# A change to a kernel

A Trainium2 kernel in Tile for eight cores. Each change is traced through the code before it is run; then its result is given, and at the end why.

## The inputs

From the reference program:

~~~python
kernel_name = 'mk_adj_resnorm_d4_adj_r2_ca4e2f'
~~~

The reference program's inputs, by name, type and shape, before any split over the cores:

~~~text
x: bfloat16 [1354, 256]
adj: bfloat16 [1354, 1354]
L0_gnn_weight: bfloat16 [256, 256]
L1_gnn_W_sa: bfloat16 [256, 256]
L1_gnn_a_sa: bfloat16 [1, 512]
L1_gnn_W_gcnb: bfloat16 [256, 256]
L1_gnn_b_gcnb: bfloat16 [256]
L1_gnn_Wa: bfloat16 [1, 512]
L1_gnn_ba: bfloat16 [1]
L1_gnn_Wb: bfloat16 [1, 512]
L1_gnn_bb: bfloat16 [1]
L2_gnn_W: bfloat16 [256, 256]
L2_gnn_b: bfloat16 [256]
L3_gnn_W_stack: bfloat16 [2, 256, 512]
~~~

## The kernel

This version passes the check below.

~~~python
import numpy as np
import concourse.bass as bass
from concourse import mybir
from concourse.masks import make_identity
A = mybir.AluOpType
F = mybir.ActivationFunctionType
BF = mybir.dt.bfloat16
F32 = mybir.dt.float32
X = mybir.AxisListType.X
ET = mybir.EngineType
NK = 11
PB = 42
KB = 112
L = 128 + PB
TAIL = 1242
BIG = 1e30
EPS = 1e-5
COL = [128 * k for k in range(8)] + [1024, 1136, TAIL]
KP = [128] * 8 + [KB] * 3
TILES = ((0, 128), (1, PB))
BANKS = ((0, 3), (3, 6), (6, 8), (8, 11))
def input_shard_spec():
    return {}
def kernel(tc, ins, outs):
    nc = tc.nc
    V, S, G, PE, SP = nc.vector, nc.scalar, nc.gpsimd, nc.tensor, nc.sync
    x, adj, out = ins["x"], ins["adj"], outs[0]
    pid = SP.partition_id()
    vtab = np.ones((8, PB, 1), np.float32)
    for c in range(8):
        for r in range(14):
            if 14 * c + r < 6:
                vtab[c, 28 + r, 0] = 0.0
    vt_dram = nc.inline_tensor(vtab, name="own_valid")
    from contextlib import ExitStack
    with ExitStack() as es:
        cst = es.enter_context(tc.sbuf_pool(name="cst", bufs=1))
        wk = es.enter_context(tc.sbuf_pool(name="wk", bufs=2))
        psd = es.enter_context(tc.psum_pool(name="psd", bufs=1))
        pss = es.enter_context(tc.psum_pool(name="pss", bufs=7))
        def ct(shape, dt, name):
            return cst.tile(shape, dt, name=name)
        def ps(bf=False):
            if bf:
                return pss.tile([128, 1024], BF, name="ps")
            return pss.tile([128, 512], F32, name="ps")
        XA, XB, XTA, XTB = {}, {}, {}, {}
        for n in (1, 2):
            XA[n] = ct([128, 2, 8, 128], BF, f"xga{n}")
        for n in (3, 4, 5):
            XA[n] = ct([128, 8, 256], BF, f"xga{n}")
        for n in (1, 2, 3, 4, 5):
            XB[n] = ct([KB, 3, 256], BF, f"xgb{n}")
        for n in (3, 4):
            XTA[n] = ct([128, 2, 8, 128], BF, f"xtga{n}")
            XTB[n] = ct([128, 2, 3, KB], BF, f"xtgb{n}")
        srgA = ct([128, 8, 2], F32, "srgA")
        srgB = ct([KB, 3, 2], F32, "srgB")
        cdA = ct([128, 8], F32, "cdA")
        cdB = ct([PB, 8], F32, "cdB")
        shared = [t[:] for d in (XA, XB, XTA, XTB) for t in d.values()] + [srgA[:], srgB[:], cdA[:], cdB[:]]
        cc = es.enter_context(tc.collective(replica_groups=[list(range(8))], shared_outs=shared, sems=24))
        es.enter_context(tc.manual_schedule(engines={ET.PE, ET.Activation, ET.DVE, ET.Pool, ET.SP}))
        sems = iter(cc.sems)
        def bcast(dst, src, pat, rearrange=False):
            s = next(sems)
            kw = {"rearrange": pat} if rearrange else {"repeat": pat}
            inc = cc.remote_dma_broadcast_einops(dst, src, remote_sem=s, sizes={"r": 14} if "r)" in pat else None, **kw)
            cc.wait_inc(s, inc, acquire=[dst])
        w0 = ct([128, 2, 256], BF, "w0")
        xa = ct([128, NK, 256], BF, "xa")
        ar = ct([128, 1354], BF, "ar")
        br = ct([PB, 1354], BF, "br")
        x0 = ct([128, 2, 256], BF, "x0")
        adjv = adj[1024:1248, :].rearrange("(k c r) n -> c k r n", c=8, r=14)
        adjt = adj[TAIL:1354, :].rearrange("(c r) n -> c r n", r=14)
        xv = x[1024:1248, :].rearrange("(k c r) n -> c k r n", c=8, r=14)
        xt = x[TAIL:1354, :].rearrange("(c r) n -> c r n", r=14)
        wsa = ct([128, 2, 256], BF, "wsa")
        abc = ct([128, 512], BF, "abc")
        S.preload_act_table_set("exp_and_others")
        S.dma_start(out=w0[:], in_=ins["L0_gnn_weight"].rearrange("(h p) f -> p h f", p=128))
        S.dma_start(out=xa[:, 0:4, :], in_=x[0:512, :].rearrange("(k p) f -> p k f", p=128))
        SP.dma_start(out=ar[:, 0:768], in_=adj[bass.ds(pid * 128, 128), 0:768])
        SP.dma_start(out=br[0:28, :], in_=adjv[bass.ds(pid, 1), :, :, :])
        SP.dma_start(out=br[28:42, :], in_=adjt[bass.ds(pid, 1), :, :])
        SP.dma_start(out=ar[:, 768:1354], in_=adj[bass.ds(pid * 128, 128), 768:1354])
        SP.dma_start(out=xa[:, 4:8, :], in_=x[512:1024, :].rearrange("(k p) f -> p k f", p=128))
        SP.dma_start(out=xa[0:KB, 8:10, :], in_=x[1024:1248, :].rearrange("(k p) f -> p k f", p=KB))
        SP.dma_start(out=xa[0:KB, 10, :], in_=x[TAIL:1354, :])
        SP.dma_start(out=wsa[:], in_=ins["L1_gnn_W_sa"].rearrange("(h p) f -> p h f", p=128))
        SP.dma_start(out=abc[:], in_=ins["L1_gnn_a_sa"][:, :].broadcast_to([128, 512]))
        SP.dma_start(out=x0[:, 0, :], in_=x[bass.ds(pid * 128, 128), :])
        SP.dma_start(out=x0[0:28, 1, :], in_=xv[bass.ds(pid, 1), :, :, :])
        SP.dma_start(out=x0[28:42, 1, :], in_=xt[bass.ds(pid, 1), :, :])
        ownv = ct([PB, 1], F32, "ownv")
        SP.dma_start(out=ownv[:], in_=vt_dram[bass.ds(pid, 1), :, :])
        zer = ct([128, 512], BF, "zer")
        V.memset(zer[:], 0.0)
        ident = ct([128, 128], BF, "ident")
        make_identity(nc, ident[:])
        adjT = ct([128, NK, L], BF, "adjT")
        V.memset(adjT[96:128, 8:11, :], 0.0)
        onesb = ct([128, 128], BF, "onesb")
        V.memset(onesb[:], 1.0)
        vones = ct([128, 128], BF, "vones")
        V.memset(vones[:], 1.0)
        V.memset(vones[0:6, :], 0.0)
        epsc = ct([128, 1], F32, "epsc")
        V.memset(epsc[:], EPS)
        mhalf = ct([128, 1], F32, "mhalf")
        V.memset(mhalf[:], -0.5)
        srs = ct([128, 2], F32, "srs")
        V.memset(srs[:, 0:1], 1.0)
        V.memset(srs[:, 1:2], -0.01)
        rcd = ct([128, 2], F32, "rcd")
        w3 = ct([128, 2, 2, 512], BF, "w3")
        SP.dma_start(out=w3[:], in_=ins["L3_gnn_W_stack"].rearrange("l (h p) f -> p l h f", p=128))
        wb = ct([128, 2, 258], BF, "wb")
        SP.dma_start(out=wb[:, :, 0:256], in_=ins["L1_gnn_W_gcnb"].rearrange("(h p) f -> p h f", p=128))
        wab = ct([128, 4, 2], BF, "wab")
        SP.dma_start(out=wab[:, :, 0:1], in_=ins["L1_gnn_Wa"].rearrange("o (q p) -> p q o", p=128))
        SP.dma_start(out=wab[:, :, 1:2], in_=ins["L1_gnn_Wb"].rearrange("o (q p) -> p q o", p=128))
        bias1 = ct([128, 258], BF, "bias1")
        G.memset(bias1[:], 0.0)
        SP.dma_start(out=bias1[0:1, 0:256], in_=ins["L1_gnn_b_gcnb"][:].unsqueeze(0))
        SP.dma_start(out=bias1[0:1, 256:257], in_=ins["L1_gnn_ba"][:].unsqueeze(0))
        SP.dma_start(out=bias1[0:1, 257:258], in_=ins["L1_gnn_bb"][:].unsqueeze(0))
        w2 = ct([128, 2, 256], BF, "w2")
        SP.dma_start(out=w2[:], in_=ins["L2_gnn_W"].rearrange("(h p) f -> p h f", p=128))
        b2 = ct([128, 256], BF, "b2")
        SP.dma_start(out=b2[:], in_=ins["L2_gnn_b"][:].unsqueeze(0).broadcast_to([128, 256]))
        onef = ct([1, 1], F32, "onef")
        V.memset(onef[:], 1.0)
        arm = ct([128, 1354], BF, "arm")
        brm = ct([PB, 1354], BF, "brm")
        bigm = ct([128, NK, L], BF, "bigm")
        maskT = ct([128, NK, L], BF, "maskT")
        dg = ct([128, 2, 128], BF, "dg")
        V.memset(dg[:, 1, 0:PB], 0.0)
        dummy = psd.tile([128, 512], F32, name="dummy")
        def fill(n, N=512):
            for _ in range(n):
                PE.matmul(dummy[:, 0:N], lhsT=zer[:, 0:128], rhs=zer[:, 0:N], start=True, stop=True, skip_group_check=True)
        fill(7)
        ba = ct([128, NK, 256], BF, "ba")
        V.tensor_scalar(out=ba[:, 0:4, :], in0=xa[:, 0:4, :], scalar1=0.0, scalar2=None, op0=A.is_gt)
        V.tensor_scalar(out=brm[:], in0=br[:], scalar1=0.0, scalar2=None, op0=A.not_equal)
        V.tensor_scalar(out=arm[:], in0=ar[:], scalar1=0.0, scalar2=None, op0=A.not_equal)
        sw = ct([128, 2, 256], BF, "sw")
        S.activation(sw[:], w0[:], F.Sign)
        bwT = ct([128, 2, 256], BF, "bwT")
        pt = ps(True)
        for h in range(2):
            for q in range(2):
                PE.transpose(pt[:, h * 256 + q * 128:h * 256 + q * 128 + 128], sw[:, q, h * 128:h * 128 + 128], ident[:])
        S.copy(bwT[:].rearrange("p h f -> p (h f)"), pt[:, 0:512])
        fill(2)
        for gi, (k0, k1) in enumerate(BANKS):
            pt = ps(True)
            Pk = KP[k0]
            for k in range(k0, k1):
                o = (k - k0) * L
                PE.transpose(pt[0:Pk, o:o + 128], ar[:, COL[k]:COL[k] + Pk], ident[:])
            for k in range(k0, k1):
                o = (k - k0) * L
                PE.transpose(pt[0:Pk, o + 128:o + L], br[:, COL[k]:COL[k] + Pk], ident[0:PB, 0:PB])
            dst = adjT[0:Pk, k0:k1, :].rearrange("p k i -> p (k i)")
            n = (k1 - k0) * L
            if gi % 2 == 0:
                V.tensor_copy(dst, pt[0:Pk, 0:n])
            else:
                S.copy(dst, pt[0:Pk, 0:n])
        V.memset(adjT[0:6, 10, :], 0.0)
        V.tensor_scalar(out=ba[:, 4:8, :], in0=xa[:, 4:8, :], scalar1=0.0, scalar2=None, op0=A.is_gt)
        V.tensor_scalar(out=ba[0:KB, 8:11, :], in0=xa[0:KB, 8:11, :], scalar1=0.0, scalar2=None, op0=A.is_gt)
        def aggmm(pt, h, k, lhs, mat):
            PE.matmul(pt[h][:, 0:L], lhsT=lhs, rhs=mat[0:KP[k], k, :],
                      start=(k == 0), stop=(k == NK - 1), skip_group_check=True)
        def pair():
            return ps(), ps()
        def evac2(pt, name):
            st = wk.tile([128, L], BF, name=name + "0"), wk.tile([128, L], BF, name=name + "1")
            V.tensor_copy(st[0][:], pt[0][:, 0:L])
            S.copy(st[1][:], pt[1][:, 0:L])
            return st
        def dense(st, t, w_of, n, extra=None):
            P = TILES[t][1]
            pt = ps()
            for h in range(2):
                PE.matmul(pt[0:P, 0:n], lhsT=st[h][:, 128 * t:128 * t + P], rhs=w_of(h),
                          start=(h == 0), stop=(h == 1 and extra is None), skip_group_check=True)
            if extra is not None:
                extra(pt, P, t)
            return pt
        def wt(shape, dt, name):
            return wk.tile(shape, dt, name=name)
        def ln_stats(y, t, P):
            st = wt([128, 6], F32, f"bst{t}")
            mv = wt([128, 2], F32, f"bmv{t}")
            V.bn_stats(st[0:P], y)
            return st, mv
        def ln_aggr(st, mv, t, P, pool):
            rs = wt([128, 1], F32, f"brs{t}")
            V.bn_aggr(mv[0:P], st[0:P])
            if pool:
                V.tensor_scalar(out=mv[0:P, 1:2], in0=mv[0:P, 1:2], scalar1=EPS, scalar2=None, op0=A.add)
                G.tensor_tensor(out=rs[0:P], in0=mv[0:P, 1:2], in1=mhalf[0:P], op=A.pow)
            else:
                S.activation(rs[0:P], mv[0:P, 1:2], F.Ln, bias=epsc[0:P])
                S.activation(rs[0:P], rs[0:P], F.Exp, scale=-0.5)
            return rs
        def ln_apply(y, mv, rs, P, dst):
            V.tensor_scalar(out=dst, in0=y, scalar1=mv[0:P, 0:1], scalar2=rs[0:P], op0=A.subtract, op1=A.mult)
        def tv(T, t, h):
            P = TILES[t][1]
            return T[:, 256 * t + h * P:256 * t + (h + 1) * P]
        def pe_T(xs, t):
            P = TILES[t][1]
            pt = ps(True)
            for h in range(2):
                PE.transpose(pt[:, h * P:h * P + P], xs[0:P, t, h * 128:h * 128 + 128], ident[0:P, 0:P])
            return pt
        M = ct([128, 2, 2, 256], BF, "M")
        def m_T(l):
            wT = wt([128, 4, 256], BF, "wT")
            for g in range(2):
                pt = ps(True)
                for q in range(2):
                    for h in range(2):
                        PE.transpose(pt[:, q * 256 + h * 128:q * 256 + h * 128 + 128],
                                     w3[:, l, h, (2 * g + q) * 128:(2 * g + q) * 128 + 128], ident[:])
                dst = wT[:, 2 * g:2 * g + 2, :].rearrange("p a b -> p (a b)")
                S.copy(dst, pt[:, 0:512])
            return wT
        def m_mm(l, wT):
            pt = ps()
            for h in range(2):
                for q in range(2):
                    PE.matmul(pt[:, h * 256:h * 256 + 256], lhsT=wT[:, q, h * 128:h * 128 + 128], rhs=wT[:, 2 + q, :],
                              start=(h == 0 and q == 0), stop=(q == 1), skip_group_check=True)
            S.copy(M[:, l].rearrange("p a b -> p (a b)"), pt[:])
        wlr = ct([128, 2, 2], F32, "wlr")
        junk = ct([128, 256], F32, "junk")
        wlb = ct([128, 2, 128], BF, "wlb")
        wrb = ct([128, 2, 128], BF, "wrb")
        p0 = pair()
        for k in range(NK):
            for h in range(2):
                aggmm(p0, h, k, ba[0:KP[k], k, h * 128:h * 128 + 128], adjT)
        def wvec(s):
            for h in range(2):
                V.tensor_tensor_reduce(out=junk[:], in0=wsa[:, h, :], in1=abc[:, s * 256:s * 256 + 256],
                                       op0=A.mult, op1=A.add, scale=1.0, scalar=0.0, accum_out=wlr[:, h, s:s + 1])
        wvec(1)
        for h in range(2):
            V.tensor_scalar(out=wrb[:, h, :], in0=ident[:], scalar1=wlr[:, h, 1:2], scalar2=None, op0=A.mult)
        ownvb = ct([PB, 1], BF, "ownvb")
        V.tensor_copy(ownvb[:], ownv[:])
        pwr = ps()
        for h in range(2):
            PE.matmul(pwr[:, h * 128:h * 128 + 128], lhsT=onesb[:], rhs=wrb[:, h, :], start=(h == 0), stop=True, skip_group_check=True)
        wrr = ct([128, 256], F32, "wrr")
        t0 = evac2(p0, "aggs")
        wvec(0)
        fill(1)
        po = [dense(t0, t, lambda h: bwT[:, h, :], 256) for t in range(2)]
        S.copy(wrr[:], pwr[:, 0:256])
        wT0 = m_T(0)
        fill(3)
        pC = ps()
        for k in range(NK):
            PE.matmul(pC[0:KP[k], k:k + 1], lhsT=arm[:, COL[k]:COL[k] + KP[k]], rhs=onesb[:, 0:1], start=(k == 0), stop=False, skip_group_check=True)
        for k in range(NK):
            PE.matmul(pC[0:KP[k], k:k + 1], lhsT=brm[:, COL[k]:COL[k] + KP[k]], rhs=ownvb[:], start=False, stop=True, skip_group_check=True)
        cds = ct([128, NK], F32, "cds")
        x1 = ct([128, 2, 256], BF, "x1")
        x1T = ct([128, 340], BF, "x1T")
        sro = ct([128, 2, 2], F32, "sro")
        srr = ct([128, 2], F32, "srr")
        y = [wt([128, 256], F32, f"y{t}") for t in range(2)]
        def y_l0(t, P):
            V.scalar_tensor_tensor(out=y[t][0:P], in0=po[t][0:P, 0:256], scalar=0.0, in1=x0[0:P, t, :], op0=A.max, op1=A.add)
        def sr(t, P):
            V.tensor_tensor_reduce(out=junk[0:P], in0=x1[0:P, t, :], in1=wrr[0:P], op0=A.mult, op1=A.add,
                                   scale=1.0, scalar=0.0, accum_out=srr[0:P, t:t + 1])
            V.tensor_scalar(out=sro[0:P, t, :], in0=srs[0:P], scalar1=srr[0:P, t:t + 1], scalar2=None, op0=A.mult)
        y_l0(0, 128)
        stA, mvA = ln_stats(y[0][:], 0, 128)
        rsA = ln_aggr(stA, mvA, 0, 128, True)
        y_l0(1, PB)
        ln_apply(y[0][:], mvA, rsA, 128, x1[:, 0, :])
        bcast(XA[1][:, 0], x1[:, 0, 0:128], "R p f -> S p R f")
        bcast(XA[1][:, 1], x1[:, 0, 128:256], "R p f -> S p R f")
        stB, mvB = ln_stats(y[1][0:PB], 1, PB)
        rsB = ln_aggr(stB, mvB, 1, PB, True)
        pt = pe_T(x1, 0)
        S.copy(x1T[:, 0:256], pt[:, 0:256])
        for h in range(2):
            V.tensor_scalar(out=wlb[:, h, :], in0=onesb[:], scalar1=wlr[:, h, 0:1], scalar2=None, op0=A.mult)
        ln_apply(y[1][0:PB], mvB, rsB, PB, x1[0:PB, 1, :])
        fill(2)
        pt = pe_T(x1, 1)
        S.copy(x1T[:, 256:340], pt[:, 0:84])
        sr(0, 128)
        bcast(srgA[:], sro[:, 0, :], "R p f -> S p R f")
        bcast(XB[1][:], x1[0:PB, 1, :], "R (k r) f -> S (R r) k f")
        V.tensor_scalar(out=bigm[:], in0=adjT[:], scalar1=0.0, scalar2=BIG, op0=A.is_equal, op1=A.mult)
        slb = ct([128, L], F32, "slb")
        psl = ps()
        for h in range(2):
            for t, P in TILES:
                PE.matmul(psl[:, 128 * t:128 * t + P], lhsT=wlb[:, h, :], rhs=tv(x1T, t, h), start=(h == 0 and t == 0), stop=(h == 1), skip_group_check=True)
        S.copy(slb[:], psl[:, 0:L])
        eg = ct([1, L], F32, "eg")
        fill(1)
        def x1k(k, h):
            return XA[1][:, h, k, :] if k < 8 else XB[1][:, k - 8, h * 128:h * 128 + 128]
        pT = pair()
        pU = pair()
        pR = ps()
        for h in range(2):
            for k in range(8):
                aggmm(pT, h, k, x1k(k, h), adjT)
        for h in range(2):
            for k in range(8, NK):
                aggmm(pT, h, k, x1k(k, h), adjT)
        eT = ct([128, NK, L], BF, "eT")
        def extra1(pt, P, t):
            for h in range(2):
                PE.matmul(pt[0:P, 256:258], lhsT=tv(x1T, t, h), rhs=wab[:, 2 + h, :], start=False, stop=False, skip_group_check=True)
            PE.matmul(pt[0:P, 0:258], lhsT=onesb[:, 0:P], rhs=bias1[:], start=False, stop=True, skip_group_check=True)
        for k in range(NK):
            K = KP[k]
            u = wk.tile([128, L], F32, name="u", bufs=4)
            sg = srgA[:, k, :] if k < 8 else srgB[:, k - 8, :]
            V.scalar_tensor_tensor(out=u[0:K], in0=slb[0:K], scalar=sg[:, 0:1], in1=bigm[0:K, k, :], op0=A.add, op1=A.max)
            S.activation(eT[0:K, k, :], u[0:K], F.Exp, bias=sg[:, 1:2], scale=-0.99)
            if k == 1:
                sr(1, PB)
                bcast(srgB[:], sro[0:PB, 1, :], "R (k r) f -> S (R r) k f")
            if k == 3:
                V.tensor_copy(cds[:, 0:8], pC[:, 0:8])
                V.tensor_copy(cds[0:KB, 8:11], pC[0:KB, 8:11])
                bcast(cdA[:], cds[:, 0:8], "R p S -> S p R", rearrange=True)
                bcast(cdB[:], cds[0:KB, 8:11], "R (S r) k -> S (k r) R", rearrange=True)
            PE.matmul(pR[:, 0:L], lhsT=onesb[0:K, :], rhs=eT[0:K, k, :], start=(k == 0), stop=(k == NK - 1), skip_group_check=True)
            for kk in ([k - 1] if k > 0 else []) + ([k] if k == NK - 1 else []):
                for h in range(2):
                    aggmm(pU, h, kk, x1k(kk, h), eT)
        V.tensor_copy(wb[:, :, 256:258], wab[:, 0:2, :])
        S.activation(eg[:], slb[0:1, :], F.Exp, scale=0.01)
        Ts = evac2(pT, "aggs")
        pBt = [dense(Ts, t, lambda h: wb[:, h, :], 258, extra1) for t in range(2)]
        V.tensor_scalar(out=maskT[:], in0=adjT[:], scalar1=0.0, scalar2=None, op0=A.not_equal)
        Rrow = ct([1, L], F32, "Rrow")
        V.scalar_tensor_tensor(out=Rrow[:], in0=eg[:], scalar=EPS, in1=pR[0:1, 0:L], op0=A.mult, op1=A.add)
        Us = evac2(pU, "aggs2")
        def row_to_cols(pt, row, c0):
            for t, P in TILES:
                PE.matmul(pt[0:P, c0 + t:c0 + t + 1], lhsT=row[0:1, 128 * t:128 * t + P], rhs=onef[:], start=(c0 == 0 and t == 0), stop=True, skip_group_check=True)
        pRc = ps()
        row_to_cols(pRc, Rrow, 0)
        pAt = [dense(Us, t, lambda h: wsa[:, h, :], 256) for t in range(2)]
        th, cab, zb, rr = {}, {}, {}, {}
        for t, P in TILES:
            th[t] = wt([128, 2], F32, f"th{t}")
            cab[t] = wt([128, 2], F32, f"cab{t}")
            zb[t] = wt([128, 256], F32, f"zb{t}")
            rr[t] = wt([128, 1], F32, f"rr{t}")
            S.activation(th[t][0:P], pBt[t][0:P, 256:258], F.Tanh, scale=0.5)
        for t, P in TILES:
            V.tensor_scalar(out=cab[t][0:P, 1:2], in0=th[t][0:P, 1:2], scalar1=1.0, scalar2=None, op0=A.add)
        for t, P in TILES:
            V.reciprocal(rr[t][0:P], pRc[0:P, t:t + 1])
        for t, P in TILES:
            V.scalar_tensor_tensor(out=cab[t][0:P, 0:1], in0=th[t][0:P, 0:1], scalar=1.0, in1=rr[t][0:P], op0=A.add, op1=A.mult)
            S.activation(zb[t][0:P], pBt[t][0:P, 0:256], F.Copy, scale=cab[t][0:P, 1:2])
        x2 = ct([128, 2, 256], BF, "x2")
        pDr = ps()
        for k in range(NK):
            PE.matmul(pDr[:, 0:L], lhsT=onesb[0:KP[k], :], rhs=maskT[0:KP[k], k, :], start=(k == 0), stop=(k == NK - 1), skip_group_check=True)
        Drow = ct([1, L], F32, "Drow")
        pD = ps()
        y = [wt([128, 256], F32, f"y{t}") for t in range(2)]
        tz = [wt([128, 256], F32, f"tz{t}") for t in range(2)]
        def z_l1(t, P):
            V.scalar_tensor_tensor(out=zb[t][0:P], in0=pAt[t][0:P, 0:256], scalar=cab[t][0:P, 0:1], in1=zb[t][0:P], op0=A.mult, op1=A.add)
            S.activation(tz[t][0:P], zb[t][0:P], F.Tanh, scale=0.25)
        def y_l1(t, P):
            V.scalar_tensor_tensor(out=y[t][0:P], in0=tz[t][0:P], scalar=0.5, in1=x1[0:P, t, :], op0=A.mult, op1=A.add)
        z_l1(0, 128)
        z_l1(1, PB)
        S.copy(Drow[:], pDr[0:1, 0:L])
        row_to_cols(pD, Drow, 0)
        wT1 = m_T(1)
        m_mm(0, wT0)
        fill(1)
        m_mm(1, wT1)
        S.preload_act_table_set("natural_log_exp_and_others")
        fill(2)
        y_l1(0, 128)
        stA, mvA = ln_stats(y[0][:], 0, 128)
        rsA = ln_aggr(stA, mvA, 0, 128, True)
        y_l1(1, PB)
        ln_apply(y[0][:], mvA, rsA, 128, x2[:, 0, :])
        for h in range(2):
            bcast(XA[2][:, h], x2[:, 0, h * 128:h * 128 + 128], "R p f -> S p R f")
        stB, mvB = ln_stats(y[1][0:PB], 1, PB)
        rsB = ln_aggr(stB, mvB, 1, PB, True)
        ln_apply(y[1][0:PB], mvB, rsB, PB, x2[0:PB, 1, :])
        bcast(XB[2][:], x2[0:PB, 1, :], "R (k r) f -> S (R r) k f")
        def x2k(k, h):
            return XA[2][:, h, k, :] if k < 8 else XB[2][:, k - 8, h * 128:h * 128 + 128]
        V.tensor_reduce(out=rcd[:, 0:1], in_=cdA[:], axis=X, op=A.add)
        V.tensor_reduce(out=rcd[0:PB, 1:2], in_=cdB[:], axis=X, op=A.add)
        V.reciprocal(rcd[:, 0:1], rcd[:, 0:1])
        V.reciprocal(rcd[0:PB, 1:2], rcd[0:PB, 1:2])
        base = ct([128, 2, 256], F32, "base")
        for t, P in TILES:
            dd = wt([128, 1], F32, f"dd{t}")
            V.tensor_tensor(out=dd[0:P], in0=rcd[0:P, t:t + 1], in1=pD[0:P, t:t + 1], op=A.mult)
            V.scalar_tensor_tensor(out=base[0:P, t, :], in0=b2[0:P], scalar=dd[0:P], in1=x2[0:P, t, :], op0=A.mult, op1=A.add)
        pY = pair()
        for h in range(2):
            for k in range(8):
                aggmm(pY, h, k, x2k(k, h), maskT)
        for h in range(2):
            for k in range(8, NK):
                aggmm(pY, h, k, x2k(k, h), maskT)
        Ys = evac2(pY, "aggs")
        po = [dense(Ys, t, lambda h: w2[:, h, :], 256) for t in range(2)]
        fill(7)
        x3 = ct([128, 2, 256], BF, "x3")
        x3T = ct([128, 340], BF, "x3T")
        y = [wt([128, 256], F32, f"y{t}") for t in range(2)]
        def y_l2(t, P):
            V.scalar_tensor_tensor(out=y[t][0:P], in0=po[t][0:P, 0:256], scalar=rcd[0:P, t:t + 1], in1=base[0:P, t, :], op0=A.mult, op1=A.add)
        def emit_T(n, xs, xT, t):
            pt = pe_T(xs, t)
            if t == 0:
                S.copy(xT[:, 0:128], pt[:, 0:128])
                bcast(XTA[n][:, 0], xT[:, 0:128], "R p i -> S p R i")
                S.copy(xT[:, 128:256], pt[:, 128:256])
                bcast(XTA[n][:, 1], xT[:, 128:256], "R p i -> S p R i")
            else:
                S.copy(xT[:, 256:340], pt[:, 0:84])
                bcast(XTB[n][:], xT[:, 256:340].rearrange("p (h i) -> p h i", h=2), "R p h (k r) -> S p h k (R r)")
        def emit_N(n, xs):
            bcast(XA[n][:], xs[:, 0, :], "R p f -> S p R f")
            bcast(XB[n][:], xs[0:PB, 1, :], "R (k r) f -> S (R r) k f")
        y_l2(0, 128)
        stA, mvA = ln_stats(y[0][:], 0, 128)
        rsA = ln_aggr(stA, mvA, 0, 128, False)
        y_l2(1, PB)
        ln_apply(y[0][:], mvA, rsA, 128, x3[:, 0, :])
        emit_T(3, x3, x3T, 0)
        stB, mvB = ln_stats(y[1][0:PB], 1, PB)
        rsB = ln_aggr(stB, mvB, 1, PB, False)
        ln_apply(y[1][0:PB], mvB, rsB, PB, x3[0:PB, 1, :])
        fill(2)
        emit_T(3, x3, x3T, 1)
        emit_N(3, x3)
        def gat(l, n, xs, xsT, between, emit):
            pq = pair()
            for g in range(2):
                for h in range(2):
                    for t, P in TILES:
                        PE.matmul(pq[g][:, 128 * t:128 * t + P], lhsT=M[:, l, h, g * 128:g * 128 + 128], rhs=tv(xsT, t, h),
                                  start=(h == 0 and t == 0), stop=(h == 1), skip_group_check=True)
            qT = evac2(pq, "qT")
            between()
            sc = [ps() for _ in range(4)]
            def score(k, h):
                b = next(i for i, (k0, k1) in enumerate(BANKS) if k0 <= k < k1)
                o = (k - BANKS[b][0]) * L
                lhs = XTA[n][:, h, k, :] if k < 8 else XTB[n][:, h, k - 8, :]
                PE.matmul(sc[b][0:KP[k], o:o + L], lhsT=lhs, rhs=qT[h][:],
                          start=(h == 0 and k == BANKS[b][0]), stop=False, skip_group_check=True)
            for h in range(2):
                for k in range(8):
                    score(k, h)
            for h in range(2):
                for k in range(8, NK):
                    score(k, h)
            c1 = wt([128, 3 * L], BF, "c1")
            mp = wt([128, L], BF, "mp")
            m2 = wt([128, L], BF, "m2")
            m3 = wt([128, L], BF, "m3")
            def rmax(dst, b, K):
                w = (BANKS[b][1] - BANKS[b][0]) * L
                V.tensor_reduce(out=dst[0:K], in_=sc[b][0:K, 0:w].rearrange("p (k i) -> p i k", i=L), axis=X, op=A.max)
            def tmax(o, a, b):
                V.tensor_tensor(out=o, in0=a, in1=b, op=A.max)
            rmax(mp, 0, 128)
            S.copy(c1[:], sc[1][:, 0:3 * L])
            rmax(m2, 2, 128)
            tmax(c1[:, 0:L], c1[:, 0:L], c1[:, L:2 * L])
            tmax(mp[:], mp[:], m2[:])
            tmax(c1[:, 0:L], c1[:, 0:L], c1[:, 2 * L:3 * L])
            rmax(m3, 3, KB)
            tmax(mp[:], mp[:], c1[:, 0:L])
            tmax(mp[0:KB], mp[0:KB], m3[0:KB])
            fill(5)
            mrow = wt([128, 2], F32, "mrow")
            pm = ps(True), ps(True)
            for t, P in TILES:
                PE.transpose(pm[t][0:P, 0:128], mp[:, 128 * t:128 * t + P], ident[:])
            fill(2)
            for t, P in TILES:
                V.tensor_reduce(out=mrow[0:P, t:t + 1], in_=pm[t][0:P, 0:128], axis=X, op=A.max)
            for t, P in TILES:
                V.tensor_scalar(out=dg[0:P, t, 0:P], in0=ident[0:P, 0:P], scalar1=mrow[0:P, t:t + 1], scalar2=-1.0, op0=A.mult, op1=A.mult)
            def madd(b):
                nk = BANKS[b][1] - BANKS[b][0]
                K = KP[BANKS[b][0]]
                for t, P in TILES:
                    PE.matmul(sc[b][0:K, 0:nk * L].rearrange("p (k i) -> p k i", i=L)[:, :, 128 * t:128 * t + P],
                              lhsT=onesb[:, 0:K], rhs=dg[:, t, 0:P].unsqueeze(1).broadcast_to([128, nk, P]),
                              start=False, stop=True, skip_group_check=True)
            for b in range(3):
                madd(b)
            ex = wt([128, NK, L], BF, "ex")
            am = wt([128, NK, L], BF, "am")
            pX = pair()
            pS = ps()
            Srow = wt([1, L], F32, "Srow")
            for b, (k0, k1) in enumerate(BANKS):
                K = KP[k0]
                S.activation(ex[0:K, k0:k1, :].rearrange("p k i -> p (k i)"), sc[b][0:K, 0:(k1 - k0) * L], F.Exp)
                V.tensor_tensor(out=am[0:K, k0:k1, :], in0=ex[0:K, k0:k1, :], in1=adjT[0:K, k0:k1, :], op=A.mult)
                for k in range(k0, k1):
                    vc = vones if k == 10 else onesb
                    PE.matmul(pS[:, 0:L], lhsT=vc[0:K, :], rhs=ex[0:K, k, :], start=(k == 0), stop=(k == NK - 1), skip_group_check=True)
                if b == 0:
                    madd(3)
                if b == 3:
                    V.tensor_copy(Srow[:], pS[0:1, 0:L])
                for k in range(k0, k1):
                    for h in range(2):
                        lhs = XA[n][:, k, h * 128:h * 128 + 128] if k < 8 else XB[n][:, k - 8, h * 128:h * 128 + 128]
                        PE.matmul(pX[h][:, 0:L], lhsT=lhs, rhs=am[0:K, k, :],
                                  start=(k == 0), stop=(k == NK - 1), skip_group_check=True)
            pSc = ps()
            row_to_cols(pSc, Srow, 0)
            aX = evac2(pX, "aggs")
            rS = wt([128, 2], F32, "rS")
            for t, P in TILES:
                V.reciprocal(rS[0:P, t:t + 1], pSc[0:P, t:t + 1])
            po = [dense(aX, t, lambda h: w3[:, l, h, 0:256], 256) for t in range(2)]
            z = [wt([128, 256], F32, f"z{t}") for t in range(2)]
            def mkz(t, P):
                V.scalar_tensor_tensor(out=z[t][0:P], in0=po[t][0:P, 0:256], scalar=rS[0:P, t:t + 1], in1=xs[0:P, t, :], op0=A.mult, op1=A.add)
            mkz.po, mkz.rS = po, rS
            emit(mkz, z)
        x4 = ct([128, 2, 256], BF, "x4")
        x4T = ct([128, 340], BF, "x4T")
        def leaky(dst, zz):
            V.scalar_tensor_tensor(out=dst, in0=zz, scalar=0.01, in1=zz, op0=A.mult, op1=A.max)
        def emit4(mkz, z):
            fill(2)
            mkz(0, 128)
            leaky(x4[:, 0, :], z[0][:])
            emit_T(4, x4, x4T, 0)
            mkz(1, PB)
            leaky(x4[0:PB, 1, :], z[1][0:PB])
            fill(2)
            emit_T(4, x4, x4T, 1)
            emit_N(4, x4)
        def between3():
            fill(2)
        gat(0, 3, x3, x3T, between3, emit4)
        x6 = ct([128, 2, 256], BF, "x6")
        def emit5(mkz, z):
            y = [wt([128, 256], F32, f"y{t}") for t in range(2)]
            poB, rSB = mkz.po[1], mkz.rS
            mkz(0, 128)
            S.activation(z[1][0:PB], poB[0:PB, 0:256], F.Copy, scale=rSB[0:PB, 1:2])
            G.tensor_tensor(out=z[1][0:PB], in0=z[1][0:PB], in1=x4[0:PB, 1, :], op=A.add)
            leaky(y[0][:], z[0][:])
            V.tensor_tensor(out=y[0][:], in0=y[0][:], in1=x3[:, 0, :], op=A.add)
            stA, mvA = ln_stats(y[0][:], 0, 128)
            rsA = ln_aggr(stA, mvA, 0, 128, False)
            leaky(y[1][0:PB], z[1][0:PB])
            G.tensor_tensor(out=y[1][0:PB], in0=y[1][0:PB], in1=x3[0:PB, 1, :], op=A.add)
            ln_apply(y[0][:], mvA, rsA, 128, x6[:, 0, :])
            for q in (0, 64):
                bcast(XA[5][q:q + 64], x6[q:q + 64, 0, :], "R p f -> S p R f")
            stB, mvB = ln_stats(y[1][0:PB], 1, PB)
            rsB = ln_aggr(stB, mvB, 1, PB, False)
            ln_apply(y[1][0:PB], mvB, rsB, PB, x6[0:PB, 1, :])
            bcast(XB[5][:], x6[0:PB, 1, :], "R (k r) f -> S (R r) k f")
        gat(1, 4, x4, x4T, lambda: fill(2), emit5)
        ov = out[0:1024, :].rearrange("(k p) f -> p k f", p=128)
        SP.dma_start(out=ov[0:64], in_=XA[5][0:64])
        S.dma_start(out=ov[64:128], in_=XA[5][64:128])
        SP.dma_start(out=out[1024:1248, :].rearrange("(k p) f -> p k f", p=KB), in_=XB[5][:, 0:2, :])
        S.dma_start(out=out[1248:1354, :], in_=XB[5][6:KB, 2, :])
~~~

## The check

Each version is built for the chip and then run in the instruction-level simulator with its race detector on. The run must end, and the outputs must be finite and agree with the reference within bounds. A version can fail by a data race, a semaphore race, a deadlock, NaN or inf, wrong values, a read of memory that it has not written, or a refusal by the build. The simulator fills memory that was never written with NaN and refuses most reads of bytes that still belong to an earlier tile. Tile gives a tile its slot at its first write; tiles of one tag take their slots in the order in which the code first writes them, while other ready work may be reordered; a deadlock over slots is found when the kernel is built. The race detector takes semaphore waits and drains, with what follows from them, as order. Queue order serves between TensorE's matmuls and transposes, except in the row-tile case below; on another engine it does not order a compute instruction's write after an earlier compute instruction's read, whatever the distance. It also counts as data races, when nothing orders them, two engines on one PSUM bank and 32-partition quadrant, reads included; two matmuls from different row tiles of one tiling mode into one bank and quadrant; and two Pool instructions in which different Q7 cores both read or both write the same 16 partitions, the cores being counted from each operand's start partition. A wait on an engine's compute instruction covers its earlier compute instructions. Most reads of SBUF or PSUM bytes last written under another tensor's name are refused, padding included.

## Change 1, to the kernel above

~~~diff
--- before.py
+++ after.py
@@ -59,7 +59,7 @@
         cdA = ct([128, 8], F32, "cdA")
         cdB = ct([PB, 8], F32, "cdB")
         shared = [t[:] for d in (XA, XB, XTA, XTB) for t in d.values()] + [srgA[:], srgB[:], cdA[:], cdB[:]]
-        cc = es.enter_context(tc.collective(replica_groups=[list(range(8))], shared_outs=shared, sems=24))
+        cc = es.enter_context(tc.collective(replica_groups=[list(range(8))], shared_outs=shared, sems=26))
         es.enter_context(tc.manual_schedule(engines={ET.PE, ET.Activation, ET.DVE, ET.Pool, ET.SP}))
         sems = iter(cc.sems)
         def bcast(dst, src, pat, rearrange=False):
@@ -130,8 +130,8 @@
         SP.dma_start(out=w2[:], in_=ins["L2_gnn_W"].rearrange("(h p) f -> p h f", p=128))
         b2 = ct([128, 256], BF, "b2")
         SP.dma_start(out=b2[:], in_=ins["L2_gnn_b"][:].unsqueeze(0).broadcast_to([128, 256]))
-        onef = ct([1, 1], F32, "onef")
-        V.memset(onef[:], 1.0)
+        c128 = ct([128, 1], F32, "c128")
+        V.memset(c128[:], 1.0 / 128)
         arm = ct([128, 1354], BF, "arm")
         brm = ct([PB, 1354], BF, "brm")
         bigm = ct([128, NK, L], BF, "bigm")
@@ -146,7 +146,6 @@
         ba = ct([128, NK, 256], BF, "ba")
         V.tensor_scalar(out=ba[:, 0:4, :], in0=xa[:, 0:4, :], scalar1=0.0, scalar2=None, op0=A.is_gt)
         V.tensor_scalar(out=brm[:], in0=br[:], scalar1=0.0, scalar2=None, op0=A.not_equal)
-        V.tensor_scalar(out=arm[:], in0=ar[:], scalar1=0.0, scalar2=None, op0=A.not_equal)
         sw = ct([128, 2, 256], BF, "sw")
         S.activation(sw[:], w0[:], F.Sign)
         bwT = ct([128, 2, 256], BF, "bwT")
@@ -155,7 +154,6 @@
             for q in range(2):
                 PE.transpose(pt[:, h * 256 + q * 128:h * 256 + q * 128 + 128], sw[:, q, h * 128:h * 128 + 128], ident[:])
         S.copy(bwT[:].rearrange("p h f -> p (h f)"), pt[:, 0:512])
-        fill(2)
         for gi, (k0, k1) in enumerate(BANKS):
             pt = ps(True)
             Pk = KP[k0]
@@ -169,11 +167,13 @@
             n = (k1 - k0) * L
             if gi % 2 == 0:
                 V.tensor_copy(dst, pt[0:Pk, 0:n])
+                if gi == 0:
+                    V.tensor_scalar(out=ba[:, 4:8, :], in0=xa[:, 4:8, :], scalar1=0.0, scalar2=None, op0=A.is_gt)
+                else:
+                    V.tensor_scalar(out=ba[0:KB, 8:11, :], in0=xa[0:KB, 8:11, :], scalar1=0.0, scalar2=None, op0=A.is_gt)
             else:
                 S.copy(dst, pt[0:Pk, 0:n])
         V.memset(adjT[0:6, 10, :], 0.0)
-        V.tensor_scalar(out=ba[:, 4:8, :], in0=xa[:, 4:8, :], scalar1=0.0, scalar2=None, op0=A.is_gt)
-        V.tensor_scalar(out=ba[0:KB, 8:11, :], in0=xa[0:KB, 8:11, :], scalar1=0.0, scalar2=None, op0=A.is_gt)
         def aggmm(pt, h, k, lhs, mat):
             PE.matmul(pt[h][:, 0:L], lhsT=lhs, rhs=mat[0:KP[k], k, :],
                       start=(k == 0), stop=(k == NK - 1), skip_group_check=True)
@@ -243,7 +243,7 @@
         wlr = ct([128, 2, 2], F32, "wlr")
         junk = ct([128, 256], F32, "junk")
         wlb = ct([128, 2, 128], BF, "wlb")
-        wrb = ct([128, 2, 128], BF, "wrb")
+        wrc = ct([128, 2, 1], BF, "wrc")
         p0 = pair()
         for k in range(NK):
             for h in range(2):
@@ -253,26 +253,16 @@
                 V.tensor_tensor_reduce(out=junk[:], in0=wsa[:, h, :], in1=abc[:, s * 256:s * 256 + 256],
                                        op0=A.mult, op1=A.add, scale=1.0, scalar=0.0, accum_out=wlr[:, h, s:s + 1])
         wvec(1)
-        for h in range(2):
-            V.tensor_scalar(out=wrb[:, h, :], in0=ident[:], scalar1=wlr[:, h, 1:2], scalar2=None, op0=A.mult)
+        wvec(0)
+        V.tensor_copy(wrc[:], wlr[:, :, 1:2])
+        t0 = evac2(p0, "aggs")
+        V.tensor_scalar(out=arm[:], in0=ar[:], scalar1=0.0, scalar2=None, op0=A.not_equal)
         ownvb = ct([PB, 1], BF, "ownvb")
         V.tensor_copy(ownvb[:], ownv[:])
-        pwr = ps()
-        for h in range(2):
-            PE.matmul(pwr[:, h * 128:h * 128 + 128], lhsT=onesb[:], rhs=wrb[:, h, :], start=(h == 0), stop=True, skip_group_check=True)
-        wrr = ct([128, 256], F32, "wrr")
-        t0 = evac2(p0, "aggs")
-        wvec(0)
         fill(1)
         po = [dense(t0, t, lambda h: bwT[:, h, :], 256) for t in range(2)]
-        S.copy(wrr[:], pwr[:, 0:256])
         wT0 = m_T(0)
         fill(3)
-        pC = ps()
-        for k in range(NK):
-            PE.matmul(pC[0:KP[k], k:k + 1], lhsT=arm[:, COL[k]:COL[k] + KP[k]], rhs=onesb[:, 0:1], start=(k == 0), stop=False, skip_group_check=True)
-        for k in range(NK):
-            PE.matmul(pC[0:KP[k], k:k + 1], lhsT=brm[:, COL[k]:COL[k] + KP[k]], rhs=ownvb[:], start=False, stop=True, skip_group_check=True)
         cds = ct([128, NK], F32, "cds")
         x1 = ct([128, 2, 256], BF, "x1")
         x1T = ct([128, 340], BF, "x1T")
@@ -281,44 +271,66 @@
         y = [wt([128, 256], F32, f"y{t}") for t in range(2)]
         def y_l0(t, P):
             V.scalar_tensor_tensor(out=y[t][0:P], in0=po[t][0:P, 0:256], scalar=0.0, in1=x0[0:P, t, :], op0=A.max, op1=A.add)
-        def sr(t, P):
-            V.tensor_tensor_reduce(out=junk[0:P], in0=x1[0:P, t, :], in1=wrr[0:P], op0=A.mult, op1=A.add,
-                                   scale=1.0, scalar=0.0, accum_out=srr[0:P, t:t + 1])
-            V.tensor_scalar(out=sro[0:P, t, :], in0=srs[0:P], scalar1=srr[0:P, t:t + 1], scalar2=None, op0=A.mult)
+        psr = {}
+        def sr_mm(t, P):
+            psr[t] = ps()
+            for h in range(2):
+                PE.matmul(psr[t][0:P, 0:1], lhsT=tv(x1T, t, h), rhs=wrc[:, h, :], start=(h == 0), stop=(h == 1), skip_group_check=True)
+        def sr_out(t, P):
+            V.tensor_scalar(out=sro[0:P, t, :], in0=srs[0:P], scalar1=psr[t][0:P, 0:1], scalar2=None, op0=A.mult)
+        def wl_b(h):
+            V.tensor_scalar(out=wlb[:, h, :], in0=onesb[:], scalar1=wlr[:, h, 0:1], scalar2=None, op0=A.mult)
+        psl = ps()
+        def sl_mm(t, P):
+            for h in range(2):
+                PE.matmul(psl[:, 128 * t:128 * t + P], lhsT=wlb[:, h, :], rhs=tv(x1T, t, h), start=(h == 0 and t == 0), stop=(h == 1), skip_group_check=True)
         y_l0(0, 128)
+        wl_b(0)
         stA, mvA = ln_stats(y[0][:], 0, 128)
+        wl_b(1)
         rsA = ln_aggr(stA, mvA, 0, 128, True)
         y_l0(1, PB)
         ln_apply(y[0][:], mvA, rsA, 128, x1[:, 0, :])
         bcast(XA[1][:, 0], x1[:, 0, 0:128], "R p f -> S p R f")
         bcast(XA[1][:, 1], x1[:, 0, 128:256], "R p f -> S p R f")
+        pt = pe_T(x1, 0)
+        S.copy(x1T[:, 0:256], pt[:, 0:256])
         stB, mvB = ln_stats(y[1][0:PB], 1, PB)
         rsB = ln_aggr(stB, mvB, 1, PB, True)
-        pt = pe_T(x1, 0)
-        S.copy(x1T[:, 0:256], pt[:, 0:256])
-        for h in range(2):
-            V.tensor_scalar(out=wlb[:, h, :], in0=onesb[:], scalar1=wlr[:, h, 0:1], scalar2=None, op0=A.mult)
+        pC = ps()
+        for k in range(NK):
+            PE.matmul(pC[0:KP[k], k:k + 1], lhsT=arm[:, COL[k]:COL[k] + KP[k]], rhs=onesb[:, 0:1], start=(k == 0), stop=False, skip_group_check=True)
+        sr_mm(0, 128)
+        sl_mm(0, 128)
+        sr_out(0, 128)
+        bcast(srgA[:], sro[:, 0, :], "R p f -> S p R f")
+        fill(1)
         ln_apply(y[1][0:PB], mvB, rsB, PB, x1[0:PB, 1, :])
-        fill(2)
         pt = pe_T(x1, 1)
         S.copy(x1T[:, 256:340], pt[:, 0:84])
-        sr(0, 128)
-        bcast(srgA[:], sro[:, 0, :], "R p f -> S p R f")
         bcast(XB[1][:], x1[0:PB, 1, :], "R (k r) f -> S (R r) k f")
         V.tensor_scalar(out=bigm[:], in0=adjT[:], scalar1=0.0, scalar2=BIG, op0=A.is_equal, op1=A.mult)
+        fill(1)
+        sl_mm(1, PB)
+        sr_mm(1, PB)
         slb = ct([128, L], F32, "slb")
-        psl = ps()
-        for h in range(2):
-            for t, P in TILES:
-                PE.matmul(psl[:, 128 * t:128 * t + P], lhsT=wlb[:, h, :], rhs=tv(x1T, t, h), start=(h == 0 and t == 0), stop=(h == 1), skip_group_check=True)
         S.copy(slb[:], psl[:, 0:L])
-        eg = ct([1, L], F32, "eg")
-        fill(1)
+        sr_out(1, PB)
+        bcast(srgB[:], sro[0:PB, 1, :], "R (k r) f -> S (R r) k f")
+        for k in range(NK):
+            PE.matmul(pC[0:KP[k], k:k + 1], lhsT=brm[:, COL[k]:COL[k] + KP[k]], rhs=ownvb[:], start=False, stop=True, skip_group_check=True)
+        V.tensor_copy(wb[:, :, 256:258], wab[:, 0:2, :])
+        eg = ct([128, L], F32, "eg")
         def x1k(k, h):
             return XA[1][:, h, k, :] if k < 8 else XB[1][:, k - 8, h * 128:h * 128 + 128]
         pT = pair()
         pU = pair()
         pR = ps()
+        pBt = [ps(), ps()]
+        for t, P in TILES:
+            PE.matmul(pBt[t][0:P, 0:258], lhsT=onesb[:, 0:P], rhs=bias1[:], start=True, stop=False, skip_group_check=True)
+            for h in range(2):
+                PE.matmul(pBt[t][0:P, 256:258], lhsT=tv(x1T, t, h), rhs=wab[:, 2 + h, :], start=False, stop=False, skip_group_check=True)
         for h in range(2):
             for k in range(8):
                 aggmm(pT, h, k, x1k(k, h), adjT)
@@ -326,19 +338,12 @@
             for k in range(8, NK):
                 aggmm(pT, h, k, x1k(k, h), adjT)
         eT = ct([128, NK, L], BF, "eT")
-        def extra1(pt, P, t):
-            for h in range(2):
-                PE.matmul(pt[0:P, 256:258], lhsT=tv(x1T, t, h), rhs=wab[:, 2 + h, :], start=False, stop=False, skip_group_check=True)
-            PE.matmul(pt[0:P, 0:258], lhsT=onesb[:, 0:P], rhs=bias1[:], start=False, stop=True, skip_group_check=True)
         for k in range(NK):
             K = KP[k]
             u = wk.tile([128, L], F32, name="u", bufs=4)
             sg = srgA[:, k, :] if k < 8 else srgB[:, k - 8, :]
             V.scalar_tensor_tensor(out=u[0:K], in0=slb[0:K], scalar=sg[:, 0:1], in1=bigm[0:K, k, :], op0=A.add, op1=A.max)
             S.activation(eT[0:K, k, :], u[0:K], F.Exp, bias=sg[:, 1:2], scale=-0.99)
-            if k == 1:
-                sr(1, PB)
-                bcast(srgB[:], sro[0:PB, 1, :], "R (k r) f -> S (R r) k f")
             if k == 3:
                 V.tensor_copy(cds[:, 0:8], pC[:, 0:8])
                 V.tensor_copy(cds[0:KB, 8:11], pC[0:KB, 8:11])
@@ -348,20 +353,26 @@
             for kk in ([k - 1] if k > 0 else []) + ([k] if k == NK - 1 else []):
                 for h in range(2):
                     aggmm(pU, h, kk, x1k(kk, h), eT)
-        V.tensor_copy(wb[:, :, 256:258], wab[:, 0:2, :])
-        S.activation(eg[:], slb[0:1, :], F.Exp, scale=0.01)
-        Ts = evac2(pT, "aggs")
-        pBt = [dense(Ts, t, lambda h: wb[:, h, :], 258, extra1) for t in range(2)]
+        Ts = wk.tile([128, L], BF, name="aggs0"), wk.tile([128, L], BF, name="aggs1")
+        for h in range(2):
+            V.tensor_copy(Ts[h][:], pT[h][:, 0:L])
+        S.activation(eg[:], slb[:], F.Exp, scale=0.01)
+        def pb_mm(t, P):
+            for h in range(2):
+                PE.matmul(pBt[t][0:P, 0:258], lhsT=Ts[h][:, 128 * t:128 * t + P], rhs=wb[:, h, :], start=False, stop=(h == 1), skip_group_check=True)
+        pb_mm(0, 128)
         V.tensor_scalar(out=maskT[:], in0=adjT[:], scalar1=0.0, scalar2=None, op0=A.not_equal)
-        Rrow = ct([1, L], F32, "Rrow")
-        V.scalar_tensor_tensor(out=Rrow[:], in0=eg[:], scalar=EPS, in1=pR[0:1, 0:L], op0=A.mult, op1=A.add)
+        Rrow = ct([128, L], F32, "Rrow")
+        V.scalar_tensor_tensor(out=Rrow[:], in0=eg[:], scalar=EPS, in1=pR[:, 0:L], op0=A.mult, op1=A.add)
         Us = evac2(pU, "aggs2")
-        def row_to_cols(pt, row, c0):
+        def row_to_cols(pt, row):
             for t, P in TILES:
-                PE.matmul(pt[0:P, c0 + t:c0 + t + 1], lhsT=row[0:1, 128 * t:128 * t + P], rhs=onef[:], start=(c0 == 0 and t == 0), stop=True, skip_group_check=True)
+                PE.matmul(pt[0:P, t:t + 1], lhsT=row[:, 128 * t:128 * t + P], rhs=c128[:], start=(t == 0), stop=True, skip_group_check=True)
         pRc = ps()
-        row_to_cols(pRc, Rrow, 0)
-        pAt = [dense(Us, t, lambda h: wsa[:, h, :], 256) for t in range(2)]
+        row_to_cols(pRc, Rrow)
+        pAt = [dense(Us, 0, lambda h: wsa[:, h, :], 256)]
+        pb_mm(1, PB)
+        pAt.append(dense(Us, 1, lambda h: wsa[:, h, :], 256))
         th, cab, zb, rr = {}, {}, {}, {}
         for t, P in TILES:
             th[t] = wt([128, 2], F32, f"th{t}")
@@ -370,17 +381,16 @@
             rr[t] = wt([128, 1], F32, f"rr{t}")
             S.activation(th[t][0:P], pBt[t][0:P, 256:258], F.Tanh, scale=0.5)
         for t, P in TILES:
-            V.tensor_scalar(out=cab[t][0:P, 1:2], in0=th[t][0:P, 1:2], scalar1=1.0, scalar2=None, op0=A.add)
-        for t, P in TILES:
             V.reciprocal(rr[t][0:P], pRc[0:P, t:t + 1])
         for t, P in TILES:
+            V.tensor_scalar(out=cab[t][0:P, 1:2], in0=th[t][0:P, 1:2], scalar1=1.0, scalar2=None, op0=A.add)
             V.scalar_tensor_tensor(out=cab[t][0:P, 0:1], in0=th[t][0:P, 0:1], scalar=1.0, in1=rr[t][0:P], op0=A.add, op1=A.mult)
             S.activation(zb[t][0:P], pBt[t][0:P, 0:256], F.Copy, scale=cab[t][0:P, 1:2])
         x2 = ct([128, 2, 256], BF, "x2")
         pDr = ps()
         for k in range(NK):
             PE.matmul(pDr[:, 0:L], lhsT=onesb[0:KP[k], :], rhs=maskT[0:KP[k], k, :], start=(k == 0), stop=(k == NK - 1), skip_group_check=True)
-        Drow = ct([1, L], F32, "Drow")
+        Drow = ct([128, L], F32, "Drow")
         pD = ps()
         y = [wt([128, 256], F32, f"y{t}") for t in range(2)]
         tz = [wt([128, 256], F32, f"tz{t}") for t in range(2)]
@@ -391,8 +401,8 @@
             V.scalar_tensor_tensor(out=y[t][0:P], in0=tz[t][0:P], scalar=0.5, in1=x1[0:P, t, :], op0=A.mult, op1=A.add)
         z_l1(0, 128)
         z_l1(1, PB)
-        S.copy(Drow[:], pDr[0:1, 0:L])
-        row_to_cols(pD, Drow, 0)
+        S.copy(Drow[:], pDr[:, 0:L])
+        row_to_cols(pD, Drow)
         wT1 = m_T(1)
         m_mm(0, wT0)
         fill(1)
@@ -449,6 +459,23 @@
         def emit_N(n, xs):
             bcast(XA[n][:], xs[:, 0, :], "R p f -> S p R f")
             bcast(XB[n][:], xs[0:PB, 1, :], "R (k r) f -> S (R r) k f")
+        qT = {n: [ct([128, L], BF, f"qT{n}{g}") for g in range(2)] for n in (3, 4)}
+        def q_A(l, n, xsT):
+            pq = pair()
+            for g in range(2):
+                for h in range(2):
+                    PE.matmul(pq[g][:, 0:128], lhsT=M[:, l, h, g * 128:g * 128 + 128], rhs=tv(xsT, 0, h), start=(h == 0), stop=(h == 1), skip_group_check=True)
+            return pq
+        def q_Aev(n, pq):
+            V.tensor_copy(qT[n][0][:, 0:128], pq[0][:, 0:128])
+            S.copy(qT[n][1][:, 0:128], pq[1][:, 0:128])
+        def q_B(l, n, xsT):
+            pq = pair()
+            for g in range(2):
+                for h in range(2):
+                    PE.matmul(pq[g][:, 0:PB], lhsT=M[:, l, h, g * 128:g * 128 + 128], rhs=tv(xsT, 1, h), start=(h == 0), stop=(h == 1), skip_group_check=True)
+            V.tensor_copy(qT[n][0][:, 128:L], pq[0][:, 0:PB])
+            S.copy(qT[n][1][:, 128:L], pq[1][:, 0:PB])
         y_l2(0, 128)
         stA, mvA = ln_stats(y[0][:], 0, 128)
         rsA = ln_aggr(stA, mvA, 0, 128, False)
@@ -457,25 +484,20 @@
         emit_T(3, x3, x3T, 0)
         stB, mvB = ln_stats(y[1][0:PB], 1, PB)
         rsB = ln_aggr(stB, mvB, 1, PB, False)
+        pq = q_A(0, 3, x3T)
         ln_apply(y[1][0:PB], mvB, rsB, PB, x3[0:PB, 1, :])
         fill(2)
+        q_Aev(3, pq)
         emit_T(3, x3, x3T, 1)
+        q_B(0, 3, x3T)
         emit_N(3, x3)
-        def gat(l, n, xs, xsT, between, emit):
-            pq = pair()
-            for g in range(2):
-                for h in range(2):
-                    for t, P in TILES:
-                        PE.matmul(pq[g][:, 128 * t:128 * t + P], lhsT=M[:, l, h, g * 128:g * 128 + 128], rhs=tv(xsT, t, h),
-                                  start=(h == 0 and t == 0), stop=(h == 1), skip_group_check=True)
-            qT = evac2(pq, "qT")
-            between()
+        def gat(l, n, xs, xsT, emit):
             sc = [ps() for _ in range(4)]
             def score(k, h):
                 b = next(i for i, (k0, k1) in enumerate(BANKS) if k0 <= k < k1)
                 o = (k - BANKS[b][0]) * L
                 lhs = XTA[n][:, h, k, :] if k < 8 else XTB[n][:, h, k - 8, :]
-                PE.matmul(sc[b][0:KP[k], o:o + L], lhsT=lhs, rhs=qT[h][:],
+                PE.matmul(sc[b][0:KP[k], o:o + L], lhsT=lhs, rhs=qT[n][h][:],
                           start=(h == 0 and k == BANKS[b][0]), stop=False, skip_group_check=True)
             for h in range(2):
                 for k in range(8):
@@ -524,25 +546,36 @@
             am = wt([128, NK, L], BF, "am")
             pX = pair()
             pS = ps()
-            Srow = wt([1, L], F32, "Srow")
-            for b, (k0, k1) in enumerate(BANKS):
+            Srow = wt([128, L], F32, "Srow")
+            def softmax(b):
+                k0, k1 = BANKS[b]
                 K = KP[k0]
                 S.activation(ex[0:K, k0:k1, :].rearrange("p k i -> p (k i)"), sc[b][0:K, 0:(k1 - k0) * L], F.Exp)
                 V.tensor_tensor(out=am[0:K, k0:k1, :], in0=ex[0:K, k0:k1, :], in1=adjT[0:K, k0:k1, :], op=A.mult)
-                for k in range(k0, k1):
+            def s_mm(b):
+                for k in range(*BANKS[b]):
                     vc = vones if k == 10 else onesb
-                    PE.matmul(pS[:, 0:L], lhsT=vc[0:K, :], rhs=ex[0:K, k, :], start=(k == 0), stop=(k == NK - 1), skip_group_check=True)
-                if b == 0:
-                    madd(3)
-                if b == 3:
-                    V.tensor_copy(Srow[:], pS[0:1, 0:L])
-                for k in range(k0, k1):
+                    PE.matmul(pS[:, 0:L], lhsT=vc[0:KP[k], :], rhs=ex[0:KP[k], k, :], start=(k == 0), stop=(k == NK - 1), skip_group_check=True)
+            def x_mm(b):
+                for k in range(*BANKS[b]):
                     for h in range(2):
                         lhs = XA[n][:, k, h * 128:h * 128 + 128] if k < 8 else XB[n][:, k - 8, h * 128:h * 128 + 128]
-                        PE.matmul(pX[h][:, 0:L], lhsT=lhs, rhs=am[0:K, k, :],
-                                  start=(k == 0), stop=(k == NK - 1), skip_group_check=True)
+                        PE.matmul(pX[h][:, 0:L], lhsT=lhs, rhs=am[0:KP[k], k, :], start=(k == 0), stop=(k == NK - 1), skip_group_check=True)
+            softmax(0)
+            s_mm(0)
+            madd(3)
+            for b in range(1, 4):
+                softmax(b)
+            x_mm(0)
+            s_mm(1)
+            x_mm(1)
+            s_mm(2)
+            s_mm(3)
+            x_mm(2)
+            V.tensor_copy(Srow[:], pS[:, 0:L])
+            x_mm(3)
             pSc = ps()
-            row_to_cols(pSc, Srow, 0)
+            row_to_cols(pSc, Srow)
             aX = evac2(pX, "aggs")
             rS = wt([128, 2], F32, "rS")
             for t, P in TILES:
@@ -564,12 +597,13 @@
             emit_T(4, x4, x4T, 0)
             mkz(1, PB)
             leaky(x4[0:PB, 1, :], z[1][0:PB])
-            fill(2)
+            pq = q_A(1, 4, x4T)
             emit_T(4, x4, x4T, 1)
+            q_Aev(4, pq)
+            q_B(1, 4, x4T)
+            fill(1)
             emit_N(4, x4)
-        def between3():
-            fill(2)
-        gat(0, 3, x3, x3T, between3, emit4)
+        gat(0, 3, x3, x3T, emit4)
         x6 = ct([128, 2, 256], BF, "x6")
         def emit5(mkz, z):
             y = [wt([128, 256], F32, f"y{t}") for t in range(2)]
@@ -584,15 +618,15 @@
             leaky(y[1][0:PB], z[1][0:PB])
             G.tensor_tensor(out=y[1][0:PB], in0=y[1][0:PB], in1=x3[0:PB, 1, :], op=A.add)
             ln_apply(y[0][:], mvA, rsA, 128, x6[:, 0, :])
-            for q in (0, 64):
-                bcast(XA[5][q:q + 64], x6[q:q + 64, 0, :], "R p f -> S p R f")
+            for q in (0, 32, 64, 96):
+                bcast(XA[5][q:q + 32], x6[q:q + 32, 0, :], "R p f -> S p R f")
             stB, mvB = ln_stats(y[1][0:PB], 1, PB)
             rsB = ln_aggr(stB, mvB, 1, PB, False)
             ln_apply(y[1][0:PB], mvB, rsB, PB, x6[0:PB, 1, :])
             bcast(XB[5][:], x6[0:PB, 1, :], "R (k r) f -> S (R r) k f")
-        gat(1, 4, x4, x4T, lambda: fill(2), emit5)
+        gat(1, 4, x4, x4T, emit5)
         ov = out[0:1024, :].rearrange("(k p) f -> p k f", p=128)
-        SP.dma_start(out=ov[0:64], in_=XA[5][0:64])
-        S.dma_start(out=ov[64:128], in_=XA[5][64:128])
+        for q in (0, 32, 64, 96):
+            (S if q % 64 else SP).dma_start(out=ov[q:q + 32], in_=XA[5][q:q + 32])
         SP.dma_start(out=out[1024:1248, :].rearrange("(k p) f -> p k f", p=KB), in_=XB[5][:, 0:2, :])
         S.dma_start(out=out[1248:1354, :], in_=XB[5][6:KB, 2, :])
~~~

### Trace

1. The hunks in order.
- `sems=24` becomes 26.
- `onef` [1,1] becomes `c128` [128,1] holding 1/128.
- The `arm` compare moves down; `fill(2)` goes; the `ba` compares move into the `gi` loop.
- `wrb`, `pwr` and `wrr` go and `wrc` [128,2,1] comes; `wvec(0)` moves up.
- `sr` becomes `sr_mm`/`sr_out` through PSUM `psr[t]`; `psl` is split per tile; `pC` is written in two separated loops.
- `pBt` is opened with the bias before `pT`, and `pb_mm` finishes it.
- `eg`, `Rrow`, `Drow` and `Srow` become 128 rows; `row_to_cols` uses `c128`.
- `qT` moves to `cst`, with `q_A`, `q_Aev` and `q_B`.
- The softmax loop is split into `softmax`, `s_mm` and `x_mm`.
- `XA[5]` goes out in four 32-partition pieces.

2. Semaphores. Layer 1 takes `XA[1]` twice, `srgA`, `XB[1]`, `srgB`, `cdA` and `cdB`: 7. Layer 2 takes 3, giving 10. `emit_T`+`emit_N` for n=3 take 5, giving 15, and for n=4 another 5, giving 20. `emit5` takes 4+1, giving 25 of 26. The iterator does not run out, and every broadcast has its own semaphore.

3. `ba` and `adjT`. At gi=0 `ba[:, 4:8]` is written, at gi=2 `ba[0:KB, 8:11]`; both precede the `p0` matmuls in code. `adjT[0:6, 10]` is still cleared after the gi=3 copy. `arm` is written before its only reader, the first `pC` loop. These reads find written bytes.

4. `wrc` copies `wlr[:, :, 1:2]` after both `wvec` calls, so both h are written. `sr_mm(0)`: lhsT `tv(x1T,0,h)` is [128,128] and rhs is [128,1], with start at h=0. The product x1·wr has the same bf16 roundings as the old `wrb`/`wrr` route. `sr_out` takes `psr[t][0:P, 0:1]` as a pointer scalar in PSUM, with one SBUF tensor input. The Trainium skill's PSUM page lets VectorE read PSUM and says pointer scalars are outside its one-PSUM-tensor-input limit. The operand is legal.

5. `psl` in two parts. t=0, h=0 has start and 128 output partitions, so the bits of the whole bank are cleared; h=1 adds in columns 0..127. Then t=1 writes columns 128..169 without start: bits clear there, so h=0 overwrites and h=1 adds. `slb` is copied after both. `wl_b(0)` and `wl_b(1)` precede `sl_mm(0)`, and `x1T[:, 256:340]` is copied before `sl_mm(1)`. The values are right.

6. `pC`. k=0 starts over 128 rows and clears every quadrant; k=1..10 write their own columns. The `brm` loop later adds with `start=False`. Other `ps` tiles between them sit in other banks, since each fills one bank. The sums survive the gap.

7. `pBt[t]`: the bias starts columns 0..257, the two `wab` matmuls add in 256..257, `pb_mm` adds the full 258. `bias1` has nonzeros only in row 0, so the ones product gives the bias. `wb[:, :, 256:258]` is filled before `pb_mm`. No second start hits that bank.

8. Slots of tag `ps` (7, with `dummy` elsewhere). First writes from the x1 transpose on: pt, pC, psr0, psl, pt, psr1, pBt0, pBt1, pT0, pT1, pR, pU0, pU1. At trip k=1 of the exp loop the live ones are pC, pBt0, pBt1, pT0, pT1, pR, pU0, which is 7, and pU1 is the eighth. Does this lock up? pC is let go by the two `V.tensor_copy(cds...)` at k==3, later in code than pU1's first write. DVE's path there is four `scalar_tensor_tensor` calls, needing `slb`, `srgA`, `bigm` and four `u` slots (`bufs=4`, so k=0..3 need no reuse within the loop). None needs PE work after the `brm` loop, and ACT's exps need only `u` and `srgA`. So DVE reaches the copies while PE stands at pU1, and pC frees. It is a stall, not a cycle; the releasing copies are on another engine.

9. Slots after the loop. Seven are live: pBt, pT, pR, pU. `Ts` frees two; `Rrow` frees pR; pRc takes one; `Us` frees pU; pAt takes two. Then pDr and pD make at most pBt 2, pRc, pAt 2, pDr and pD: 7. The first `m_T(1)` tile needs one free, and pRc is read by `V.reciprocal`, pBt by the `zb` activations, all earlier and independent of `m_T`. No cycle there.

10. Row sums. pR, pDr and pS come from `onesb`/`vones` with 128 output columns, so all 128 partitions hold one value; `slb` likewise. `row_to_cols` sums 128 equal values times 1/128 in fp32. The operands are [128,P] and [128,1]. `Rrow` reads all of `eg` and pR, both written on 128 rows. `row_to_cols` starts at t=0 over 128 rows and t=1 overwrites column 1. The result matches the old one.

11. `qT`. `q_A(0,3,x3T)` follows `emit_T(3,..,0)`, which copies x3T[:, 0:256]; `q_Aev` writes columns 0..127, and `q_B` writes 128..169 after x3T[:, 256:340]. Each `pq` bank starts at h=0. For n=4, l=1 is passed, as before. `score` reads `qT[n][h][:]`, all 170 columns written. Live `ps` tiles: po 2, pq 2, a transpose, another pq pair after release. That stays within seven.

12. Softmax split. `softmax(0)`, `s_mm(0)`, `madd(3)`: the fourth bank gets its max term before `softmax(3)` exponentiates it. s_mm runs k=0..2, 3..5, 6..7, 8..10, and start falls only on k=0; x_mm keeps the same ascending order. Srow is copied after `s_mm(3)`. Slots: sc 4, pm read by the `mrow` reduces, pS, pX 2: seven; pSc takes a freed sc. k=10 still uses `vones`.

13. Output. q=0 and 64 go by SP, 32 and 96 by ACT; each store reads the 32-partition slice its own broadcast acquires, and the four slices cover 128. The removed `wrr`, `wrb` and the old `wk` qT tiles outweigh the new SBUF bytes, so space is no concern. `srr` is left declared, never read.

14. Weighing. Semaphores, written bits, row sums and index ranges all close. The riskiest access is pU1's first write with seven banks held; the copies of pC at k==3, which depend on no later PE work, close it. What stays open is only how the build treats a release that stands later in the code. The forecast is a pass.

Verdict before the run: it passes the check (chance of passing: 77 in 100).

### Result

The version passed the check.

## Why change 1 passed

A near version produced NaN or inf:

~~~text
concourse.bass_interp.WorkerFailure: Worker process crashed during simulation: 1 (exit code 1), 2 (exit code 1), 3 (exit code 1), 4 (exit code 1), 6 (exit code 1), 7 (exit code 1), 8 (exit code 1)
Worker 1 raised bass_rust.NonfiniteError: dt.float32@ps_756_set:[[512, 112], [1, 510]]_acted has 938 nonfinite elements, 1.6421568627450982%
(The other workers' errors are in this exception's `raised`, and on stderr.)
~~~

From that version to this one:

~~~diff
--- before.py
+++ after.py
@@ -562,8 +562,9 @@
                         lhs = XA[n][:, k, h * 128:h * 128 + 128] if k < 8 else XB[n][:, k - 8, h * 128:h * 128 + 128]
                         PE.matmul(pX[h][:, 0:L], lhsT=lhs, rhs=am[0:KP[k], k, :], start=(k == 0), stop=(k == NK - 1), skip_group_check=True)
-            for b in range(4):
-                softmax(b)
+            softmax(0)
             s_mm(0)
             madd(3)
+            for b in range(1, 4):
+                softmax(b)
             x_mm(0)
             s_mm(1)
~~~

The softmax split could most easily have broken at the fourth score bank. `for b in range(3): madd(b)` adds the negative row maximum only to banks 0 to 2. Bank 3 gets it from the later `madd(3)`, and `softmax(3)` exponentiates `sc[3]`. In this version `softmax(0)`, `s_mm(0)` and `madd(3)` come before `for b in range(1, 4): softmax(b)`, so the exponential reads shifted scores.

The near version ran `for b in range(4): softmax(b)` before `madd(3)`. Its message names a float32 `ps` tile read on 112 partitions and 510 columns. Only bank 3 has that shape: `KP[8]` is 112 and 3 * 170 is 510. The other banks are 128 by 510, 128 by 510 and 128 by 340. The reported 938 of 57120 is 1.642%. Raw scores likely overflowed `F.Exp`; the message does not say which layer's `gat` it was. The deciding rule comes from the code: a read written ahead of the accumulating matmul gets the unshifted value.

The passing run also settles the slot stall at `pU[1]`: the `cds` copies at `k == 3` release `pC` without needing later TensorE work. A simulator pass is no chip run (not run).

The trace in hindsight. Step 12 decided it: "the fourth bank gets its max term before `softmax(3)` exponentiates it" is exactly what the near version lacked. Recounted: 7 + 3 + 5 + 5 + 5 = 25 semaphores of 26; seven `ps` tiles held when `pU[1]` is first written; about 2896 bytes per partition removed against 1364 added. Step 14 ranked the `pU[1]` slot as riskiest, although bank 3's order was the nearer danger, and left open how the build treats a release written later; the pass settles that the build accepts it here. No step rested on left-out lines.

To carry over. When a loop with a correction in one trip is split into phases, check that each correction to a buffer, here `madd(3)` into `sc[3]`, still comes before the read that depends on it.
